# A change to a kernel

A Trainium2 kernel in Tile for eight cores. Each change is traced through the code before it is run; then its result is given, and at the end why.

## The inputs

From the reference program:

~~~python
kernel_name = 'mk_macaron_d1_jaxref_r8_0d8d45'
~~~

The reference program's inputs, by name, type and shape, before any split over the cores:

~~~text
L0_attn_x: bfloat16 [2, 1024, 128]
L0_attn_Wq: bfloat16 [128, 128]
L0_attn_Wk: bfloat16 [128, 128]
L0_attn_Wv: bfloat16 [128, 128]
L0_ffn_Wqkv: bfloat16 [6, 128, 3072]
L0_ffn_q_scale: bfloat16 [6, 64]
L0_ffn_k_scale: bfloat16 [6, 64]
L0_ffn_Wo: bfloat16 [6, 1024, 128]
L0_ffn_ln_g: bfloat16 [6, 128]
L0_ffn_ln_b: bfloat16 [6, 128]
L0_ffn_W1: bfloat16 [6, 128, 682]
L0_ffn_b1: bfloat16 [6, 682]
L0_ffn_W2: bfloat16 [6, 341, 128]
L0_ffn_b2: bfloat16 [6, 128]
~~~

## The kernel

This version passes the check below. Parts that the changes do not touch are left out, as marked.

~~~python
DEBUG=1
import contextlib
import heapq
import random
import numpy as np
from concourse import bass, mybir
from concourse.bass_isa import ReduceOp
from concourse.kernels.custom_comms.mesh import tile_mesh_allgather_device
BF = mybir.dt.bfloat16
F32 = mybir.dt.float32
I32 = mybir.dt.int32
ACT = mybir.ActivationFunctionType
ALU = mybir.AluOpType
NOSYNC = mybir.DependencyInfo(mybir.DependencyClass.NoSync, mybir.DependencyReason.DATA)
NL = 6
C = 128
HX = 36
XW = HX + 2 * C
HK = 32
W1, W2 = C - 2, HK + C + 2
HB = HK + 4
NH = 16
DI = 341
NEG = -1e30
FLOOR = 1e-36
GROUPS = [list(range(8))]
A, B = 0, 1
def input_shard_spec():
    return {}
def _host_tables():
    half = np.arange(0, 64, 2, dtype=np.float64)
    inv_freq = 1.0 / 10000.0 ** (half / 64)
    base = (half + 0.4 * 64) / (1.4 * 64)
    t = np.arange(HK + 2 * C, dtype=np.float64)
    ang = inv_freq[:, None] * t[None, :]
    zeta = base[:, None] ** ((t[None, :] - 144.0) / 16.0)
    c, s = np.cos(ang), np.sin(ang)
    tabs = [c * zeta, s * zeta, c / zeta, s / zeta]
    return np.concatenate([np.tile(a, (4, 1))[:, None, :] for a in tabs], axis=1)
def _host_masks():
    j = np.arange(C)[:, None]
    a = np.arange(C)[None, :]
    own = np.where((a - j >= 0) & (a - j <= 32), 0.0, NEG)
    a32 = np.arange(32)[None, :]
    blk = np.where(a32 <= np.arange(32)[:, None], 0.0, NEG)
    ma = np.full((4, C, 4, 160), NEG)
    ma[:, :, :, :C] = own[None, :, None, :]
    for first in range(1, 4):
        for g in range(4):
            ma[first, 32 * g : 32 * g + 32, g, C:] = blk
    mb = np.concatenate([own, np.full((C, 32), NEG)], axis=1)
    mb[96:128, C:] = blk
    return np.stack([mb, mb], axis=1), ma
class Plan:
# ... lines 55 to 59 left out
    def add(self, eng, dur, fn, deps=(), acq=(), rel=()):
        alt = eng if isinstance(eng, dict) else {eng: dur}
        self.ops.append((alt, isinstance(eng, dict), fn, [d for d in deps if d is not None], acq, rel))
        return len(self.ops) - 1
    def tails(self):
        n = len(self.ops)
        tail = [0.0] * n
        for i in range(n - 1, -1, -1):
            alt, _, _, deps, _, _ = self.ops[i]
            tail[i] += min(alt.values())
            for d in deps:
                tail[d] = max(tail[d], tail[i] + self.HOP)
        return tail
    def improve(self, iters):
        n = len(self.ops)
        tails = self.tails()
        kind, first, l = [], 0, -1
        for i in range(n):
            if l + 1 < len(self.starts) and i == self.starts[l + 1]:
                first, l = i, l + 1
            kind.append((l >= 0, i - first))
        names = sorted(set(kind))
        off = dict.fromkeys(names, 0.0)
        rnd = random.Random(1)
        def order():
            return [off[k] - t for k, t in zip(kind, tails)]
        best = self.simulate(order())[0]
        for _ in range(iters):
            ks = [rnd.choice(names) for _ in range(rnd.choice((1, 1, 2, 4)))]
            old = {k: off[k] for k in ks}
            for k in ks:
                off[k] += rnd.gauss(0, 2)
            r = self.simulate(order())
            if r is not None and r[0] <= best:
                best = r[0]
            else:
                off.update(old)
        if DEBUG: print("SPAN", best, n)
        return order()
# ... lines 99 to 200 left out
def kernel(tc, ins, outs):
# ... lines 202 to 205 left out
    def inline(name, arr, dt=F32):
        return nc.inline_tensor(np.ascontiguousarray(arr.astype(mybir.dt.np(dt))), name=name)
    n2_np = np.zeros((128, 4, 128))
    rb_np = np.zeros((128, 4, 128))
# ... lines 210 to 213 left out
    sel_np = np.zeros((128, 3, HX + C - 1))
# ... lines 215 to 217 left out
    cparts = [np.concatenate([np.eye(128), np.full((128, 128), 1.0 / 128)], axis=1), np.eye(128) - 1.0 / 128, n2_np.reshape(128, 512), rb_np.reshape(128, 512), sel_np.reshape(128, 3 * (HX + C - 1))]
    cpack_np = np.concatenate(cparts, axis=1)
    offs = np.cumsum([0] + [p.shape[1] for p in cparts])
# ... lines 221 to 225 left out
    flag_d = inline("flag_tab", np.repeat(np.array([0.0, 1.0, 1.0, 1.0])[:, None, None], 128, axis=1))
# ... lines 227 to 230 left out
    ts = nc.vector.tensor_scalar
    with contextlib.ExitStack() as st:
        const = st.enter_context(tc.tile_pool(name="const", bufs=1))
        wpool = st.enter_context(tc.tile_pool(name="weights", bufs=1))
        stg = st.enter_context(tc.tile_pool(name="stage", bufs=1))
        res = st.enter_context(tc.tile_pool(name="res", bufs=2))
        wk = st.enter_context(tc.tile_pool(name="work", bufs=1))
        wk2 = st.enter_context(tc.tile_pool(name="work2", bufs=2))
        wkg = st.enter_context(tc.tile_pool(name="workg", bufs=4))
        wkr = st.enter_context(tc.tile_pool(name="workr", bufs=8))
        wkq = st.enter_context(tc.tile_pool(name="workq", bufs=4))
        ps_a = st.enter_context(tc.tile_pool(name="ps_a", bufs=4, space=PS))
        ps_s = st.enter_context(tc.tile_pool(name="ps_s", bufs=1, space=PS))
        sbank = [ps_s.tile([128, 2, 512], F32, name=f"sb{i}") for i in range(2)]
        def psum(shape, name, dt=F32, tag="a"):
            return ps_a.tile(shape, dt, name=name, tag=tag)
        nc.scalar.preload_act_table_set("natural_log_exp_and_others")
# ... lines 248 to 257 stand in the diff
        nc.sync.dma_start(out=x_tok[0:HX, 2, :], in_=x_flat[bass.ds(halo_start, HX), :])
        cpack = const.tile([128, cpack_np.shape[1]], BF, name="cpack_b")
        nc.scalar.dma_start(out=cpack[:, 0 : offs[2]], in_=cpack_d[:, 0 : offs[2]])
        ident = cpack[:, 0:128]
        onesm = cpack[:, 128:256]
        cmat = cpack[:, offs[1] : offs[2]]
        n2sel = cpack[:, offs[2] : offs[3]].rearrange("p (g c) -> p g c", g=4)
        rbsel = cpack[:, offs[3] : offs[4]].rearrange("p (g c) -> p g c", g=4)
        sel3 = cpack[:, offs[4] : offs[5]].rearrange("p (j c) -> p j c", j=3)
        flag = const.tile([128, 1], F32, name="flag")
        nc.gpsimd.dma_start(out=flag[:], in_=flag_d[bass.ds(pid % 4, 1), :, :].rearrange("o p s -> (o p) s"))
        wqk, wv, wo, w1, w2, raw = [], [], [], [], [], [None] * NL
        for l in range(NL):
            wqk.append(wpool.tile([128, 2, 4, 2, 128], BF, name=f"wqk{l}"))
            wv.append(wpool.tile([128, 1024], BF, name=f"wv{l}"))
            wo.append(wpool.tile([128, 8, 128], BF, name=f"wo{l}"))
            w1.append(wpool.tile([128, 2, 384], BF, name=f"w1_{l}"))
            w2.append(wpool.tile([128, 3, 128], BF, name=f"w2_{l}"))
        def load_weights(l, then=lambda: None, rest=lambda: None):
            raw[l] = stg.tile([128, 2048], BF, name="wqk_raw")
            for c in (1024, 0):
                nc.sync.dma_start(out=raw[l][:, c : c + 1024], in_=ins["L0_ffn_Wqkv"][l, :, c : c + 1024])
            then()
            nc.sync.dma_start(out=wv[l][:], in_=ins["L0_ffn_Wqkv"][l, :, 2048:3072])
# ... lines 282 to 288 left out
        def prep_wqk(e, l, i, g):
            c = i * 1024 + g * 256
            (nc.vector if e == "DVE" else nc.gpsimd).tensor_copy(
                wqk[l][:, i, g, :, :].rearrange("p s (h d) -> p s h d", h=4),
                raw[l][:, c : c + 256].rearrange("p (h s d) -> p s h d", h=4, s=2),
            )
        prow = const.tile([18, 128], BF, name="prow")
        qrow = const.tile([24, 128], BF, name="qrow")
        for i, nm in enumerate(["L0_ffn_q_scale", "L0_ffn_k_scale"]):
            for hf in range(2):
                r = (i * 2 + hf) * 6
                nc.scalar.dma_start(out=qrow[r : r + 6, 0:32], in_=ins[nm][:, hf * 32 : hf * 32 + 32])
        tabs_f = wk.tile([128, 4, HK + 2 * C], F32, name="tabs_f", tag="big")
        maskb = const.tile([128, 2, 160], BF, name="maskb")
# ... lines 303 to 306 left out
        def load_rest():
            nc.sync.dma_start(out=maskb[:], in_=maskb_d[:, :, :])
            for i, nm in enumerate(["L0_ffn_b2", "L0_ffn_ln_g", "L0_ffn_ln_b"]):
                nc.sync.dma_start(out=prow[6 * i : 6 * i + 6, :], in_=ins[nm][:, :])
            nc.sync.dma_start(out=cpack[:, offs[4] :], in_=cpack_d[:, offs[4] :])
        load_weights(0, load_tables, load_rest)
        wat0 = const.tile([128, 3, 128], BF, name="wat")
        for i, nm in enumerate(["L0_attn_Wq", "L0_attn_Wk", "L0_attn_Wv"]):
            nc.sync.dma_start(out=wat0[:, i, :], in_=ins[nm][:, :])
        maska = const.tile([128, 4, 160], BF, name="maska")
        nc.gpsimd.dma_start(out=maska[:], in_=maska_d[bass.ds(pid % 4, 1), :, :, :].rearrange("o p s q -> (o p) s q"))
        b1l = const.tile([128, NL, 2, 128], BF, name="b1l")
# ... lines 319 to 322 left out
        vt = [[const.tile([128, NH, 65], BF, name=f"vt{c}{k}") for k in range(2)] for c in range(2)]
        vhs = [const.tile([128, 4, 65], BF, name=f"vh{k}") for k in range(2)]
        kfb = const.tile([128, 2, 7, HK], BF, name="kfb")
        nc.vector.memset(kfb[:], 0.0)
        xzb = const.tile([128, 640], BF, name="xz")
        nc.vector.memset(xzb[:], 0.0)
        tiny = const.tile([128, 1], F32, name="tiny")
        nc.vector.memset(tiny[:], 1e-36)
        epst = const.tile([128, 1], F32, name="epst")
# ... lines 332 to 337 left out
        lnk = const.tile([128, 1], F32, name="lnk")
        nc.vector.memset(lnk[:], float(10.0 * np.log(2.0)))
        blnsel = const.tile([128, NL, 130], BF, name="blnsel")
        nc.vector.memset(blnsel[:], 0.0)
        rs_all = const.tile([128, 2 * NL * 2, NH], F32, name="rs_all")
# ... lines 343 to 353 left out
        xt = const.tile([128, HX + 2 * C], BF, name="xt")
        for j, (o, n) in enumerate([(HX, 128), (HX + 128, 128), (0, HX)]):
            tp = psum([128, 128], "tp", BF)
            nc.tensor.transpose(tp[:, 0:n], x_tok[0:n, j, :], ident[0:n, 0:n])
            nc.vector.tensor_copy(xt[:, o : o + n], tp[:, 0:n])
        def norm_b(src):
            x = res.tile([128, XW], F32, name="x2")
            xc, y = layer_norm(src, C)
            if raw[0] is not None:
                for g in range(4):
                    for i in (1, 0):
                        prep_wqk("DVE", 0, i, g)
                raw[0] = None
            tt(x[:, HX + C :], xc[:], y[:, 0:C], op=ALU.mult)
            return x
        def plan_norm_a(add, x, src, stage):
            T = {}
            c0 = 0 if stage == 0 else HX
            n = HX + C - c0
# ... lines 373 to 375 left out
            def xsq():
                T["sq"] = wk.tile([128, HX + C], BF, name="lnsqa")
# ... lines 378 to 381 left out
            def lnv():
                T["y"] = wk.tile([128, HX + C], F32, name="rstda")
# ... lines 384 to 386 left out
            def scale():
                tt(x[:, c0 : HX + C], T["xc"][:], T["y"][:, 0:n], op=ALU.mult)
                if stage == 0:
                    ts(x[:, 0:HX], x[:, 0:HX], flag[:, 0:1], None, op0=ALU.mult)
            def exchange():
                T["ev"] = halo_send(x[:, XW - HX :])
            def receive():
                ts(x[:, 0:HX], T["ev"][:, bass.ds((vpid + 7) % 8, 1), :].rearrange("p o f -> p (o f)"), flag[:, 0:1], None, op0=ALU.mult)
            h = None
            if stage == 1:
                h = add("CC", 1.9, exchange)
                h = add("DVE", 0.1, receive, [h])
# ... lines 399 to 403 left out
            return [add("DVE", 0.35, scale, [a], rel=("a",)), h]
        x_first = norm_b(xt[:, HX + C :])
        pcol = const.tile([128, 128], F32, name="pcol")
        nqs = const.tile([128, 24], F32, name="nqs")
        bq = const.tile([128, 2, NL], F32, name="bq")
        aqs = const.tile([128, 24], F32, name="aqs")
        bqb = const.tile([128, NL], BF, name="bqb")
        mrow = const.tile([NL, 1], F32, name="mrow")
        mdiag = const.tile([128, NL], BF, name="mdiag")
        def plan_params(add, st8):
# ... lines 414 to 420 left out
            def scales():
                nc.vector.tensor_copy(pcol[:, 64:88], t["q"][:, 0:24])
                ts(nqs[:], pcol[:, 64:88], -1.0, None, op0=ALU.mult)
            a = add("DVE", 0.25, repeat)
            a = add("PE", 0.1, turn_scales, [a], acq=("a",))
            sc = st8["scales"] = add("DVE", 0.2, scales, [a], rel=("a",))
# ... lines 427 to 429 left out
            def columns():
                nc.vector.tensor_copy(pcol[:, 0:18], t["p"][:, 0:18])
                for l in range(NL):
                    nc.vector.tensor_copy(blnsel[:, l, 34:35], pcol[:, 12 + l : 13 + l])
            def pairs():
# ... lines 435 to 437 left out
                tt(bqb[:], bq[:, 0, :], bq[:, 1, :], op=ALU.mult)
            def rows():
                t["m"] = psum([128, 128], "pt", BF)
                nc.tensor.transpose(t["m"][0:NL, :], bqb[:], ident)
            def largest():
                nc.vector.tensor_reduce(mrow[:], t["m"][0:NL, :], axis=mybir.AxisListType.X, op=ALU.max)
                nc.vector.memset(mdiag[:], 0.0)
                ts(mdiag[0:NL, :], ident[0:NL, 0:NL], mrow[:, 0:1], None, op0=ALU.mult)
            def spread():
                t["b"] = psum([128, NL], "pmb")
                mm(t["b"][:], lhsT=ones[:], rhs=mdiag[:], start=True, stop=True)
            def bound():
                nc.vector.tensor_reduce(shift[:, 0:1], t["b"][:], axis=mybir.AxisListType.X, op=ALU.max)
                ts(shift[:, 1:2], shift[:, 0:1], 300.0 / 8, None, op0=ALU.is_gt)
                ts(shift[:, 2:3], shift[:, 0:1], -1.03, 70.0 / 8, op0=ALU.mult, op1=ALU.add)
                tt(shift[:, 3:4], shift[:, 2:3], shift[:, 1:2], op=ALU.mult)
                ts(maska[:], maska[:], shift[:, 3:4], None, op0=ALU.add)
                ts(maskb[:], maskb[:], shift[:, 3:4], None, op0=ALU.add)
                nc.vector.memset(maskb[0:1, :, C:160], float(np.log(FLOOR) / 8))
            a = add("PE", 0.1, turn, [st8["dma_mask"]], acq=("a",))
            c = add("DVE", 0.7, columns, [a], rel=("a",))
            a = add("DVE", 0.2, pairs, [sc])
            a = add("PE", 0.1, rows, [a], acq=("a",))
            a = add("DVE", 0.4, largest, [a], rel=("a",))
            a = add("PE", 0.1, spread, [a], acq=("a",))
# ... lines 463 to 476 stand in the diff
            for j in range(3):
                mm(pb[l, part][:], lhsT=blnsel[:, l, 2 - j : 130 - j], rhs=w1[l][:, part, j * 128 : j * 128 + 128], start=(j == 0), stop=(j == 2))
        def prep_bias_add(l, part):
            nc.vector.tensor_copy(b1l[32:64, l, part, :], pb[l, part][32:64, :])
        tabs, tabb = [None] * NL, [None] * NL
        def new_tab(l):
            tabs[l] = const.tile([128, 2, 2, 2, HK + 2 * C], BF, name=f"tab{l}")
            tabb[l] = const.tile([128, 2, 2, HB], BF, name=f"tabb{l}")
        def prep_tab(e, l, i, k):
            r = (2 * i + (1 if k in (1, 3) else 0)) * 6 + l
            sc = nqs[:, r : r + 1] if k == 3 else pcol[:, 64 + r : 65 + r]
            dst, src = tabs[l][:, k // 2, i, k % 2, :], tabs_f[:, 2 * i + k // 2, :]
            if e == "ACT":
                nc.scalar.activation(dst, src, ACT.Copy, scale=sc)
            else:
                ts(dst, src, sc, None, op0=ALU.mult)
        def prep_tabb(l):
            nc.gpsimd.tensor_copy(tabb[l][:, :, :, 0 : HK + 2], tabs[l][:, :, 1, :, C:W2])
            nc.gpsimd.tensor_copy(tabb[l][:, :, :, HK + 2 :], tabs[l][:, :, 0, :, W2 - 2 : W2])
        def filler(tag):
            t = psum([128, 512], "fill", tag=tag)
            mm(t[:], lhsT=ident, rhs=cpack[:, 0:512], start=True, stop=True)
        BUFS = {"a": 4, "s0": 1, "s1": 1, "qk": 4, "sq": 2, "rot": 2, "rota": 8, "qf": 4, "rps": 4, "on": 4, "aTs": 4}
        def copy(e, dst, src):
            {"ACT": nc.scalar.copy, "DVE": nc.vector.tensor_copy, "POOL": nc.gpsimd.tensor_copy}[e](dst, src)
        def either(n):
            return {"ACT": 0.05 + n / 1200, "DVE": 0.09 + n / 960}
        ok = const.tile([128, 1], F32, name="ok")
        ok_all = const.tile([128, 8, 1], F32, name="ok_all")
        okc = const.tile([128, 1], BF, name="okc")
        cnti = const.tile([1, 1], I32, name="cnti")
        def first_pass(stage, safe):
            return stage == 0 and not safe
        def build(stage, x, src, safe):
            pl = Plan(BUFS)
            add = pl.add
# ... lines 513 to 521 stand in the diff
            def lo(e, c0, n):
                copy(e, st8["xs"][0:64, c0 : c0 + n], x[0:64, c0 + HX - HK : c0 + HX - HK + n])
            def hi(e, c0, n):
                copy(e, st8["xs"][64:128, c0 : c0 + n], x[64:128, c0 + HX - HK - 1 : c0 + HX - HK - 1 + n])
            na = plan_norm_a(add, x, src, stage)
            for c, c0, n in ((B, W2, W1), (A, 0, W2)):
                st8["xs", c] = [add({"DVE": 0.15}, None, lambda e, c0=c0, n=n, h=h: h(e, c0, n), [f] + (na if c == A else [])) for h in (lo, hi)]
            for l in range(NL):
                pl.starts.append(len(pl.ops))
                plan_layer(pl, add, st8, stage, l, safe)
            if stage == 1 and not safe:
# ... lines 533 to 539 stand in the diff
                    with tc.collective(replica_groups=GROUPS, shared_outs=[ok_all[:]], sems=1) as cc:
                        inc = cc.remote_dma_broadcast_einops(ok_all[:], ok[:], remote_sem=cc.sems[0], repeat="R p f -> S p R f")
                        cc.wait_inc(cc.sems[0], inc, acquire=[ok_all[:]])
                def count():
                    nc.vector.tensor_reduce(okc[:], ok_all[:].rearrange("p r o -> p (r o)"), axis=mybir.AxisListType.X, op=ALU.min)
                def total():
                    st8["cnt"] = psum([1, 1], "cnt")
                    mm(st8["cnt"][:], lhsT=okc[:], rhs=ones[:, 0:1], start=True, stop=True)
                def whole():
                    nc.vector.tensor_copy(cnti[:], st8["cnt"][:])
                a = add("DVE", 1.4, in_range, st8["norms"])
                a = add("CC", 3.0, tell, [a])
# ... lines 552 to 558 stand in the diff
        def plan_layer(pl, add, st8, stage, l, safe):
            par = l % 2
            T = {}
            def begin():
                T["x"], T["xs"] = st8["x"], st8["xs"]
                T["x1"] = res.tile([128, XW], F32, name="x1")
# ... lines 565 to 575 stand in the diff
                return T["xs"][:, HK + c * C : HK + c * C + C]
            def plan_project(c):
                w = W1 if c == B else C
                wh = HB if c == B else HK
                t0 = W2 if c == B else HK
                o_dep = st8["xs", c] + [b0]
                h_dep = st8["xs", A] + [b0]
                last_n2 = st8.get(("done", l - 1)) if c == B else None
                adds = []
                for g in range(4):
                    def proj(g=g):
                        pt = T["pt", c, g] = psum([128, 2, 2, w], "proj", tag="a")
                        for i in range(2):
                            for s in range(2):
                                mm(pt[:, i, s, :], lhsT=wqk[l][:, i, g, s, :], rhs=T["xs"][:, t0 : t0 + w], start=True, stop=True)
                    def evac(e, g=g):
                        T["qk", c, g] = wkg.tile([128, 2, 2, w], BF, name="qk")
                        copy(e, T["qk", c, g][:], T["pt", c, g][:])
                    def sq(e, g=g):
                        q = T["sq", c, g] = wk2.tile([128, 2, 2, w], BF, name="sq")
                        if e == "ACT":
                            nc.scalar.activation(q[:], T["qk", c, g][:], ACT.Square)
                        else:
                            tt(q[:], T["qk", c, g][:], T["qk", c, g][:], op=ALU.mult)
                    def n2(g=g):
                        if g == 0:
                            T["n2", c] = psum([128, 2 * w + wh], "n2")
                        for s in range(2):
                            mm(T["n2", c][:, 0 : 2 * w], lhsT=n2sel[:, g, :], rhs=T["sq", c, g][:, :, s, :], start=(g == 0 and s == 0), stop=(g == 3 and s == 1))
                    def rot(g=g):
                        p = T["rot", c, g] = wk2.tile([128, 2, 4, w], BF, name="rot")
                        tt(
                            p[:],
                            T["qk", c, g][:].rearrange("p i s t -> p (i s) t").unsqueeze(1).broadcast_to([128, 2, 4, w]),
                            tabs[l][:, :, :, :, t0 : t0 + w].rearrange("p j i s t -> p j (i s) t"),
                            op=ALU.mult,
# ... lines 612 to 620 left out
                    d = add({"ACT": 0.48, "DVE": 0.335}, None, sq, [b], acq=("sq",))
                    last_n2 = add("PE", 0.27, n2, [d, last_n2] + ([st8["dma_n2"]] if first_pass(stage, safe) else []), acq=("a",) if g == 0 else (), rel=("sq",))
                    e = add("DVE", 0.6, rot, [b, d] + wdep.get("t", []), acq=("rot",), rel=("qk",))
                    adds.append(add("POOL", 1.1, addp, [e], acq=("rota",), rel=("rot",)))
                def projh():
                    ph = T["ph", c] = psum([128, 4, 2, wh], "projh", tag="a")
                    for g in range(4):
                        for s in range(2):
                            if c == A:
                                mm(ph[:, g, s, :], lhsT=wqk[l][:, 1, g, s, :], rhs=T["xs"][:, 0:HK], start=True, stop=True)
                            else:
                                mm(ph[:, g, s, 0 : HK + 2], lhsT=wqk[l][:, 1, g, s, :], rhs=T["xs"][:, C:W2], start=True, stop=True)
                                mm(ph[:, g, s, HK + 2 :], lhsT=wqk[l][:, 0, g, s, :], rhs=T["xs"][:, W2 - 2 : W2], start=True, stop=True)
                def khev(e):
                    T["kh", c] = wk.tile([128, 4, 2, wh], BF, name=f"kh{c}")
                    copy(e, T["kh", c][:], T["ph", c][:])
                def sqh():
                    T["sqh", c] = wk.tile([128, 4, 2, wh], BF, name=f"sqh{c}")
                    tt(T["sqh", c][:], T["kh", c][:], T["kh", c][:], op=ALU.mult)
                def n2h():
                    for g in range(4):
                        for s in range(2):
                            mm(T["n2", c][:, 2 * w :], lhsT=n2sel[:, g, :], rhs=T["sqh", c][:, g, s, :], start=(g == 0 and s == 0), stop=(g == 3 and s == 1))
                def roth():
                    q = T["roth", c] = wk.tile([128, 2, 4, 2, wh], BF, name=f"roth{c}")
                    for j in range(2):
                        tab = tabs[l][:, j, 1, :, 0:HK] if c == A else tabb[l][:, j, :, :]
                        tt(q[:, j, :, :, :], T["kh", c][:], tab.unsqueeze(1).broadcast_to([128, 4, 2, wh]), op=ALU.mult)
# ... lines 649 to 653 left out
                d = add("DVE", 0.2, sqh, [b])
                n2h_op = add("PE", 0.14, n2h, [d, last_n2])
                def ln():
                    T["lnt", c] = wk.tile([128, 2 * w + wh], F32, name=f"lnt{c}")
                    nc.scalar.activation(T["lnt", c][:], T["n2", c][:], ACT.Ln, scale=float(2.0**20), bias=tiny[:, 0:1])
# ... lines 659 to 661 left out
                def clamp():
                    ts(T["rb", c][:], T["rb", c][:], 1e12, None, op0=ALU.min)
                f = add("ACT", 0.385, ln, [n2h_op, st8["eload"]], rel=("a",))
                f = add("ACT", 0.43, ex, [f])
                f = add("DVE", 0.145, clamp, [f])
                e = add("DVE", 0.41, roth, [b] + wdep.get("tb" if c == B else "t", []))
# ... lines 668 to 672 left out
                def kfh():
                    if c == A:
                        T["kfh", c] = wk2.tile([128, 2, 4, HK], BF, name="kfh")
                    tt(T["kfh", c][:] if c == A else kfb[:, :, 3:7, :], T["pah", c][:, :, :, 0:HK].rearrange("p g s t -> p s g t"), T["rph", c][:, :, 0:HK].unsqueeze(1).broadcast_to([128, 2, 4, HK]), op=ALU.mult)
                    if c == B:
                        for i in range(2):
                            k = HK + 2 - 2 * i
                            tt(T["qf", c][:, :, i, :, 0:2], T["pah", c][:, :, :, k : k + 2], T["rph", c][:, :, k : k + 2].unsqueeze(2).broadcast_to([128, 4, 2, 2]), op=ALU.mult)
                r = add("PE", 0.07, rph, [f], acq=("a",))
                hop_ = r
                for g in range(4):
# ... lines 684 to 686 left out
                    def rps(e, g=g):
                        T["rps", c, g] = wkg.tile([128, 2, w], BF, name="rps")
                        copy(e, T["rps", c, g][:], T["rp", c, g][:])
                    def mul(g=g):
                        if c == B:
# ... lines 692 to 697 left out
                        tt(q, T["pa", c, g][:], T["rps", c, g][:].unsqueeze(2).broadcast_to([128, 2, 2, w]), op=ALU.mult)
                    r = add("PE", 0.13, rp, [f], acq=("a",))
                    r = add(either(256), None, rps, [r], acq=("rps",), rel=("a",))
                    mult[c, g] = add("DVE", 0.335, mul, [r, adds[g]], acq=("qf",) if c == A else (), rel=("rota", "rps"))
                kfh_op[c] = add("DVE", 0.335 if c == A else 0.55, kfh, [hop_, ah] + ([mult[c, 0]] if c == B else []), rel=("a",))
            def plan_v(c, deps):
                vd = []
                for hf in range(2):
                    def vmm(hf=hf):
                        T["pv", c, hf] = psum([128, 8, 64], "vps", tag="a")
                        mm(T["pv", c, hf][:], lhsT=own(c), rhs=wv[l][:, hf * 512 : hf * 512 + 512], start=True, stop=True)
                    def vev(e, hf=hf):
                        copy(e, vt[c][par][:, hf * 8 : hf * 8 + 8, 0:64], T["pv", c, hf][:])
# ... lines 711 to 713 left out
            def xz():
                nc.gpsimd.tensor_copy(xzb[:].rearrange("p (g c) -> p g c", c=160)[:, :, 0:HK], T["xs"][:, 0:HK].unsqueeze(1).broadcast_to([128, 4, HK]))
            def vhmm():
                T["pvh"] = psum([128, 4, 64], "vhps", tag="a")
                for g in range(4):
                    mm(T["pvh"][:], lhsT=xzb[:, g * C : g * C + C], rhs=wv[l][:, g * 256 : g * 256 + 256], start=(g == 0), stop=(g == 3))
            def vhev(e):
                copy(e, vhs[par][:, :, 0:64], T["pvh"][:])
            plan_project(B)
            plan_project(A)
            a_dep = st8["xs", A] + [b0]
            a_dep = a_dep + ([st8["dma_wv"]] if first_pass(stage, safe) else [])
            plan_v(A, a_dep)
            plan_v(B, a_dep + st8["xs", B])
# ... lines 728 to 730 left out
            vready[B] = vready[B] + vready[A]
            vready[A] = vready[A] + [vhd]
            idx = (stage * NL + l) * 2
            exps, dones, fdeps = [], {}, {}
            def plan_scores(c, gp, hp):
                def scores():
# ... lines 737 to 739 left out
                    qk = [T["qf", B][:, g] if c == B else T["qf", A, g] for g in groups]
                    for i in range(2):
                        mm(sb[:, i, 0:320], lhsT=ident, rhs=maska[:, 2 * gp : 2 * gp + 2, :] if c == A else maskb[:], start=True, stop=False)
                    for s in range(2):
                        for k, g in enumerate(groups):
                            for i, r, pos in heads:
                                kf = T["kfh", A][r, s, :, :] if c == A else kfb[r, s, g : g + 4, :]
# ... lines 747 to 751 left out
                def ex_true_max():
                    for i in range(2):
# ... lines 754 to 759 left out
                        nc.scalar.activation(pbuf[c][:, 2 * hp + i, 2 * gp : 2 * gp + 2, 0:160], t[:, 0, :, :], ACT.Exp, scale=8.0)
                def ex():
                    if safe:
                        return ex_true_max()
                    nc.scalar.activation(
                        pbuf[c][:, 2 * hp : 2 * hp + 2, 2 * gp : 2 * gp + 2, 0:160],
# ... lines 766 to 769 left out
                a = add("PE", 0.95, scores, [mult[c, 2 * gp], mult[c, 2 * gp + 1], kfh_op[c], st8.get("sp")], acq=(f"s{hp}",), rel=("qf", "qf") if c == A and hp == 1 else ())
# ... lines 771 to 773 left out
            def plan_values(c, g, e):
                def values():
                    o = T["o", c, g] = psum([128, 4, 65], "o")
                    if c == A:
                        mm(o[:], lhsT=tinyl[:], rhs=tinyr[:], start=True, stop=False)
                    for h in range(4):
                        mm(o[:, h, :], lhsT=pbuf[c][:, h, g, 0:C], rhs=vt[c][par][:, 4 * g + h, :], start=c == B, stop=False)
                        mm(o[:, h, :], lhsT=pbuf[c][:, h, g, C:256], rhs=vhs[par][:, h, :] if c == A else vt[A][par][:, 4 * g + h, :], start=False, stop=c == B or h == 3)
                def norm():
                    o = T["o", c, g]
                    rs = rs_all[:, idx + c, 4 * g : 4 * g + 4]
                    nc.vector.reciprocal(rs.unsqueeze(2), o[:, :, 64:65])
                    T["on", c, g] = wkg.tile([128, 4, 64], BF, name="on")
                    tt(T["on", c, g][:], o[:, :, 0:64], rs.unsqueeze(2).broadcast_to([128, 4, 64]), op=ALU.mult)
# ... lines 788 to 790 left out
                        nc.tensor.transpose(tp[:, q, :], T["on", c, g][:, 2 * q : 2 * q + 2, :].rearrange("p a d -> p (a d)"), ident)
                def tev(e):
                    T["aT", c, g] = wkg.tile([128, 2, C], BF, name="aTs")
                    copy(e, T["aT", c, g][:], T["tp", c, g][:])
# ... lines 795 to 801 left out
                b = add("DVE", 0.56, norm, [a], acq=("on",), rel=("a",))
# ... lines 803 to 805 left out
                st8["mix", c] = add("PE", 0.14, mix, [b, st8.get(("mix", c)) if g else dones.get(B)], acq=("a",) if g == 0 else (), rel=("aTs",))
            def plan_done(c):
                o = HX + c * C
                def lo():
                    tt(T["xf"][0:64, o - 2 : o - 2 + C], T["x"][0:64, o : o + C], T["yo", c][0:64, :], op=ALU.add)
                def hi():
                    n = C if c == A else C - 1
                    tt(T["xf"][64:128, o - 1 : o - 1 + n], T["x"][64:128, o : o + n], T["yo", c][64:128, 0:n], op=ALU.add)
                def done():
                    tt(T["x1"][:, o : o + C], T["x"][:, o : o + C], T["yo", c][:], op=ALU.add)
                d = [st8["mix", c]]
                fdeps[c] = [add("DVE", 0.21, lo, d), add("DVE", 0.21, hi, d)]
                dones[c] = add("DVE", 0.21, done, d + fdeps[c], rel=("a",))
            es = {(c, gp): [plan_scores(c, gp, hp) for hp in range(2)] for c in (B, A) for gp in range(2)}
            for c in (B, A):
# ... lines 821 to 823 left out
                if c == B:
                    def exchange():
                        T["ev"] = halo_send(T["x1"][:, XW - HX :])
                    def receive():
                        ev = T["ev"][:, bass.ds((vpid + 7) % 8, 1), :].rearrange("p o f -> p (o f)")
                        ts(T["x1"][:, 0:HX], ev, flag[:, 0:1], None, op0=ALU.mult)
                        for r, k in ((slice(0, 64), 2), (slice(64, 128), 1)):
                            nc.gpsimd.tensor_copy(T["xf"][r, 0 : HX - k], T["x1"][r, k if k == 2 else 1 : HX])
                    hx = add("CC", 1.9, exchange, [dones[B]])
                    hrec = add("DVE", 0.45, receive, [hx])
            st8["done"] = dones[B]
            up, dn, every_row = slice(0, 64), slice(64, 128), slice(0, 128)
            e_dep = st8["eload"]
            split = HX + C - 1
            for c, c0, c1, deps in ((B, split, XW - 2, fdeps[B]), (A, 0, split, fdeps[A] + fdeps[B] + [hrec])):
                n = c1 - c0
                def xcm(c=c, c0=c0, n=n):
                    T["xc", c] = psum([128, n], "xc")
                    mm(T["xc", c][:], lhsT=cmat, rhs=T["xf"][:, c0 : c0 + n], start=True, stop=True)
# ... lines 843 to 853 left out
                def scale(c=c, c0=c0, n=n):
                    nc.vector.scalar_tensor_tensor(T["xn"][:, c0 : c0 + n], T["xc", c][:], pcol[:, 6 + l : 7 + l], T["rstd", c][:], op0=ALU.mult, op1=ALU.mult)
# ... lines 856 to 858 left out
                def w1m(part, c=c, c0=c0, c1=c1):
                    for j in range(3):
                        mm(T["w1", c, part][:, j, :], lhsT=w1[l][:, part, j * 128 : j * 128 + 128], rhs=T["xn"][:, c0:c1], start=False, stop=(j == 2))
# ... lines 862 to 864 left out
                def ht(c=c, n=n):
                    T["ht", c] = wk.tile([128, 3, n], BF, name=f"ht{c}")
                    tt(T["ht", c][:], T["w1", c, 0][:], T["gl", c][:], op=ALU.mult)
# ... lines 868 to 871 left out
                def out_cols(dst, r, k, t0, t1, c=c, c0=c0):
                    y0 = t0 + HX - 2 - c0
                    nc.vector.scalar_tensor_tensor(dst[r, t0 + k : t1 + k], T["y2", c][r, y0 : y0 + t1 - t0], pcol[r, l : l + 1], T["x1"][r, t0 + HX : t1 + HX], op0=ALU.add, op1=ALU.add)
                def x_lo(c=c, f=out_cols):
                    f(T["xs2"], up, HK, *((-HK, C + 1) if c == A else (C + 1, 2 * C)))
                def x_hi(c=c, f=out_cols):
                    f(T["xs2"], dn, HK + 1, *((-HK - 1, C + 1) if c == A else (C + 1, 2 * C - 1)))
                    if c == A:
                        ts(T["xs2"][dn, HK : HK + 1], T["xs2"][dn, HK : HK + 1], flag[dn, 0:1], None, op0=ALU.mult)
                def x_full(c=c, f=out_cols):
                    f(T["x2"], every_row, HX, *((0, C + 1) if c == A else (C + 1, 2 * C)))
                a = add("PE", 0.1, xcm, deps, acq=("a",))
                a = add("ACT", 0.19, xsq, [a])
                a = add("PE", 0.1, var, [a], acq=("a",))
                a = add("ACT", 0.28, lnv, [a, e_dep], rel=("a",))
                ev_ = add("ACT", 0.23, exv, [a])
                sc_ = add("DVE", 0.3, scale, [ev_], rel=("a",))
                gl_op = add("ACT", 1.28, lambda: nc.scalar.preload_act_table_set("gelu_and_others"), (exps if c == B else []) + [ev_])
                wb = [ev_, st8.get(("b", l))]
                g0 = add("PE", 0.05 + 3 * n / 1950, lambda f=w1b: f(1), wb, acq=("a",))
                g_ = add("PE", 0.05 + 3 * n / 1950, lambda f=w1m: f(1), [sc_, g0])
                g_ = add("ACT", 0.08 + n * 3 / 1200, gelu, [g_, gl_op], rel=("a",))
                e_dep = add("ACT", 1.28, lambda: nc.scalar.preload_act_table_set("natural_log_exp_and_others"), [g_])
                p0 = add("PE", 0.05 + 3 * n / 1950, lambda f=w1b: f(0), wb + [g0], acq=("a",))
# ... lines 896 to 902 stand in the diff
            if first_pass(stage, safe) and l + 1 < NL:
                plan_prep(add, st8, l + 1, [dones[B]])
        def plan_prep(add, st8, l, deps, tab=None):
            w = {}
            for g in range(4):
                w[g] = [] if l == 0 else [add({"DVE": 0.14, "POOL": 0.35}, None, lambda e, i=i, g=g: prep_wqk(e, l, i, g), deps) for i in (1, 0)]
            tb0 = add("SP", 0.0, lambda: new_tab(l), deps + [st8["scales"]])
            w["t"] = [add({"DVE": 0.28, "ACT": 0.4}, None, lambda e, i=i, k=k: prep_tab(e, l, i, k), [tb0, tab]) for i in (1, 0) for k in range(4)]
            w["tb"] = [add("POOL", 0.35, lambda: prep_tabb(l), w["t"])]
            b_ = []
            for part in range(2):
                a = add("PE", 0.2, lambda part=part: prep_bias_mm(l, part), deps + [st8["sp"]], acq=("a",))
                b_.append(add("DVE", 0.2, lambda part=part: prep_bias_add(l, part), [a], rel=("a",)))
            w["all"] = sum((w[g] for g in range(4)), [])
            st8["w", l] = w
            st8["b", l] = add("SP", 0.0, lambda: None, b_)
        def halo_send(src):
            ev = wk.tile([128, 8, HX], F32, name="halo_all")
            with tc.collective(replica_groups=GROUPS, shared_outs=[ev[:]], sems=1) as cc:
                inc = cc.remote_dma_broadcast_einops(ev[:], src, remote_sem=cc.sems[0], repeat="R p f -> S p R f")
                cc.wait_inc(cc.sems[0], inc, acquire=[ev[:]])
            return ev
        def once(shape, dt, name):
            if name not in made:
                made[name] = const.tile(shape, dt, name=name)
            return made[name]
        def forward(safe):
# ... lines 930 to 936 stand in the diff
                mm(pw[:], lhsT=wat0[:, 0, :], rhs=wat0[:, 1, :], start=True, stop=True)
                nc.vector.tensor_copy(wqkm[:], pw[:])
# ... lines 939 to 946 stand in the diff
            every = wk.tile([128, 8, 2 * C], BF, name="every", tag="big")
            tile_mesh_allgather_device(tc, every[:], mine[:], "R p f -> S p R f", replica_groups=GROUPS)
            gb = [pbuf[c][:].rearrange("p h g q -> p (h g q)").rearrange("p (n q) -> p n q", n=4) for c in range(2)]
            kfl = gb[0][:, 0, :]
            nc.vector.tensor_copy(kfl.rearrange("p (r f) -> p r f", r=4), every[:, bass.ds(vpid & 4, 4), :])
            qT = once([128, 2 * C], BF, "qT")
            pq = psum([128, 2 * C], "pq")
            mm(pq[:], lhsT=wqkm[:], rhs=mine[:], start=True, stop=True)
            nc.vector.tensor_copy(qT[:], pq[:])
            vg = gb[0][:, 1, :].rearrange("p (a b) -> p a b", a=8)
            for t in (1, 0):
                for hf in range(2):
                    mm(sbank[t][:, hf, :], lhsT=qT[:, t * 128 : (t + 1) * 128], rhs=kfl[:, hf * 512 : (hf + 1) * 512], start=True, stop=True)
            mx = [once([128, 4], F32, f"mx{t}") for t in range(2)]
            sm = [once([128, 4], F32, f"sm{t}") for t in range(2)]
            for t in (1, 0):
                for hf in range(2):
                    nc.vector.tensor_reduce(mx[t][:, 2 + hf : 3 + hf], sbank[t][:, hf, :], axis=mybir.AxisListType.X, op=ALU.max)
                tt(mx[t][:, 0:1], mx[t][:, 2:3], mx[t][:, 3:4], op=ALU.max)
                ts(mx[t][:, 1:2], mx[t][:, 0:1], -1.0, None, op0=ALU.mult)
# ... lines 967 to 971 left out
            for hf in range(2):
# ... lines 973 to 975 left out
                nc.scalar.copy(vg[:, hf * 4 : hf * 4 + 4, :].rearrange("p a b -> p (a b)"), pv[:])
            for t in (1, 0):
                nc.vector.reciprocal(sm[t][:, 1:2], sm[t][:, 0:1])
                tp = psum([128, 8, 128], "tpg", BF)
                for j in range(8):
                    nc.tensor.transpose(tp[:, j, :], pg[t][:, j * 128 : (j + 1) * 128], ident)
                nc.vector.tensor_copy(ptb[t][:, 0:4, :], tp[:, 0:4, :])
                nc.scalar.copy(ptb[t][:, 4:8, :], tp[:, 4:8, :])
                og = psum([128, C], "og")
                for j in range(8):
                    mm(og[:], lhsT=ptb[t][:, j, :], rhs=vg[:, j, :], start=(j == 0), stop=(j == 7))
                on = once([128, C], BF, f"on{t}")
                ts(on[:], og[:], sm[t][:, 1:2], float(1.0 / np.sqrt(128.0)), op0=ALU.mult, op1=ALU.mult)
                nc.tensor.transpose(att[:, t, :], on[:], ident)
            x2f = once([128, 2 * C], F32, "x2f")
            x2fb = once([128, 2 * C], BF, "x2fb")
            for t in (1, 0):
                tt(x2f[:, t * C : t * C + C], x1f[:, t * C : t * C + C], att[:, t, :], op=ALU.add)
                nc.vector.tensor_copy(x2fb[:, t * C : t * C + C], x2f[:, t * C : t * C + C])
            for c in range(2):
# ... lines 996 to 1002 stand in the diff
            fot = once([128, 2, 128], BF, "fot")
            nc.vector.tensor_copy(fot[:], fo[:])
            every3 = wk.tile([128, 8, 256], BF, name="every3", tag="big")
            tile_mesh_allgather_device(tc, every3[:], fot[:].rearrange("p a d -> p (a d)"), "R p f -> S p R f", replica_groups=GROUPS)
            ofl = out[:, :, :].rearrange("b n d -> (b n) d").rearrange("(r p) d -> p r d", p=128)
            e3 = every3[:].rearrange("p r (a d) -> p (r a) d", a=2)
            for i, eng in enumerate((nc.sync, nc.scalar)):
                eng.dma_start(out=ofl[:, 8 * i : 8 * i + 8], in_=e3[:, 8 * i : 8 * i + 8])
        forward(False)
        good = nc.values_load(cnti[:], min_val=0, max_val=128)
        with tc.If(good < 128):
            nc.vector.memset(maskb[0:1, :, C:160], NEG)
            forward(True)
~~~

## The check

Each version is built for the chip and then run in the instruction-level simulator with its race detector on. The run must end, and the outputs must be finite and agree with the reference within bounds. A version can fail by a data race, a semaphore race, a deadlock, NaN or inf, wrong values, a read of memory that it has not written, or a refusal by the build. The simulator fills memory that was never written with NaN and refuses most reads of bytes that still belong to an earlier tile. Tile gives a tile its slot at its first write; tiles of one tag take their slots in the order in which the code first writes them, while other ready work may be reordered; a deadlock over slots is found when the kernel is built.

## Change 1, to the kernel above

~~~diff
--- before.py
+++ after.py
@@ -248,10 +248,17 @@
         pbuf = [const.tile([128, 4, 4, 256], BF, name=f"pb{c}") for c in range(2)]
         made = {}
         def empty_columns(c):
-            (nc.gpsimd if c == A or made else nc.vector).memset(pbuf[c][:, :, :, 160:256], 0.0)
-            (nc.gpsimd if c == A or made else nc.vector).memset(pbuf[c][0:1, :, :, 160:256], FLOOR)
+            (nc.gpsimd if c == A or made else nc.vector).memset(pbuf[c][:, :, :, 160:256], FLOOR)
         for c in range(2):
             empty_columns(c)
+        ones = const.tile([128, 128], BF, name="ones")
+        nc.vector.memset(ones[:], 1.0)
+        tinyl = const.tile([128, 128], BF, name="tinyl")
+        nc.vector.memset(tinyl[:], 0.0)
+        nc.vector.memset(tinyl[0:1, :], float(np.sqrt(FLOOR)))
+        tinyr = const.tile([128, 4, 65], BF, name="tinyr")
+        nc.vector.memset(tinyr[:], 0.0)
+        nc.vector.memset(tinyr[0:1, :, 64:65], float(np.sqrt(FLOOR)))
         x_tok = const.tile([128, 3, 128], BF, name="x_tok")
         halo_start = ((pid + 7) % 8) * 256 + (256 - HX)
         nc.sync.dma_start(out=x_tok[:, 0:2, :], in_=x_flat[bass.ds(pid * 256, 256), :].rearrange("(a p) d -> p a d", p=128))
@@ -463,14 +470,6 @@
             a = add("DVE", 1.0, bound, [a] + [st8["dma_mask"]], rel=("a",))
             return add("SP", 0.0, lambda: None, [a, c])
         shift = const.tile([128, 4], F32, name="shift")
-        ones = const.tile([128, 128], BF, name="ones")
-        nc.vector.memset(ones[:], 1.0)
-        tinyl = const.tile([128, 128], BF, name="tinyl")
-        nc.vector.memset(tinyl[:], 0.0)
-        nc.vector.memset(tinyl[0:1, :], float(np.sqrt(FLOOR)))
-        tinyr = const.tile([128, 4, 65], BF, name="tinyr")
-        nc.vector.memset(tinyr[:], 0.0)
-        nc.vector.memset(tinyr[0:1, :, 64:65], float(np.sqrt(FLOOR)))
         pb = {}
         def prep_bias_mm(l, part):
             pb[l, part] = psum([128, 128], "pb", tag="a")
@@ -513,9 +512,9 @@
             st8 = {"x": x, "eload": None, "done": None}
             def first():
                 st8["xs"] = wk2.tile([128, HK + 2 * C], BF, name="xs")
-            f = add("SP", 0.0, first)
+            f = st8["f"] = add("SP", 0.0, first)
             if first_pass(stage, safe):
-                for nm, t in (("raw", 0.3), ("n2", 1.5), ("tab", 3.0), ("wv", 4.0), ("mask", 5.5)):
+                for nm, t in (("raw", 0.1), ("n2", 0.5), ("tab", 2.0), ("wv", 3.0), ("mask", 3.5)):
                     st8["dma_" + nm] = add("DMA" + nm, t, lambda: None)
                 st8["sp"] = plan_params(add, st8)
                 plan_prep(add, st8, 0, [st8["dma_raw"]], st8["dma_tab"])
@@ -533,7 +532,7 @@
                 def in_range():
                     t = wk.tile([128, 2, 2 * NL * 2 * NH], F32, name="in_range", tag="big")
                     rs = rs_all[:].rearrange("p a b -> p (a b)")
-                    ts(t[:, 0, :], rs, 1e30, None, op0=ALU.is_lt)
+                    ts(t[:, 0, :], rs, 1e27, None, op0=ALU.is_lt)
                     nc.vector.scalar_tensor_tensor(t[:, 1, :], rs, 1e-30, t[:, 0, :], op0=ALU.is_gt, op1=ALU.mult)
                     nc.vector.tensor_reduce(ok[:], t[:, 1, :], axis=mybir.AxisListType.X, op=ALU.min)
                 def tell():
@@ -552,7 +551,7 @@
                 a = add("DVE", 0.1, count, [a])
                 a = add("PE", 0.1, total, [a], acq=("a",))
                 add("DVE", 0.1, whole, [a], rel=("a",))
-            best = [-t for t in pl.tails()] if safe else pl.improve(300)
+            best = [-t for t in pl.tails()] if safe else pl.improve(10)
             with tc.manual_schedule(engines={mybir.EngineType.PE, mybir.EngineType.Activation, mybir.EngineType.DVE, mybir.EngineType.Pool}):
                 pl.run(best, filler)
             return st8["x"]
@@ -565,11 +564,12 @@
                 T["x2"] = res.tile([128, XW], F32, name="x2")
                 T["xn"] = wk.tile([128, XW - 2], BF, name="xn")
                 T["xf"] = wk.tile([128, XW - 2], BF, name="xf")
-                st8["x"], st8["xs"] = T["x2"], wk2.tile([128, HK + 2 * C], BF, name="xs")
-                T["xs2"] = st8["xs"]
+                st8["x"] = T["x2"]
+                if l + 1 < NL:
+                    st8["xs"] = T["xs2"] = wk2.tile([128, HK + 2 * C], BF, name="xs")
                 if first_pass(stage, safe) and l + 1 < NL:
                     load_weights(l + 1)
-            b0 = add("SP", 0.0, begin, [st8["done"]] + st8["xs", A] + st8["xs", B] if l == 0 else [st8["done"]])
+            b0 = add("SP", 0.0, begin, [st8["f"]] + st8["xs", B] if l == 0 else [st8["done"]])
             wdep = st8.get(("w", l), {})
             mult, kfh_op, vready = {}, {}, {}
             def own(c):
@@ -896,7 +896,7 @@
                 p_ = add("PE", 0.05 + 3 * n / 1950, lambda f=w1m: f(0), [sc_, p0])
                 h_ = add("DVE", 0.08 + n * 3 / 960, ht, [g_, p_], rel=("a",))
                 y_ = add("PE", n * 3 / 1950, y2, [h_], acq=("a",))
-                st8["xs", c] = [add("DVE", 0.08 + n / 960, x_lo, [y_]), add("DVE", 0.08 + n / 960 + (0.1 if c == A else 0), x_hi, [y_])]
+                st8["xs", c] = [] if l == NL - 1 else [add("DVE", 0.08 + n / 960, x_lo, [y_]), add("DVE", 0.08 + n / 960 + (0.1 if c == A else 0), x_hi, [y_])]
                 add("DVE", 0.08 + n / 960, x_full, [y_] + st8["xs", c], rel=("a",))
             st8["eload"] = e_dep
             st8["done", l] = dones[A]
@@ -930,7 +930,10 @@
             x = norm_b(xt[:, HX + C :]) if safe else x_first
             x = build(0, x, xt, safe)
             x1f = once([128, 2 * C], F32, "x1f")
-            nc.vector.scalar_tensor_tensor(x1f[:], x[:, HX:], 0.5, xt[:, HX:], op0=ALU.mult, op1=ALU.add)
+            xb1 = once([128, 2 * C], BF, "xb1")
+            for dst in (xb1, x1f):
+                for t0, t1 in ((C + 1, 2 * C), (0, C + 1)):
+                    nc.vector.scalar_tensor_tensor(dst[:, t0:t1], x[:, HX + t0 : HX + t1], 0.5, xt[:, HX + t0 : HX + t1], op0=ALU.mult, op1=ALU.add)
             wqkm, wvt = once([128, 128], BF, "wqkm"), once([128, 128], BF, "wvt")
             if not safe:
                 pw = psum([128, 128], "pw")
@@ -939,8 +942,6 @@
                 pw = psum([128, 128], "pw", BF)
                 nc.tensor.transpose(pw[:], wat0[:, 2, :], ident)
                 nc.vector.tensor_copy(wvt[:], pw[:])
-            xb1 = once([128, 2 * C], BF, "xb1")
-            nc.vector.tensor_copy(xb1[:], x1f[:])
             mine = once([128, 2 * C], BF, "mine")
             xc, y = layer_norm(xb1[:], 2 * C)
             tt(mine[:], xc[:], y[:, 0 : 2 * C], op=ALU.mult)
@@ -996,7 +997,8 @@
                 empty_columns(c)
             x = build(1, norm_b(x2fb[:, C:]), x2fb, safe)
             fin = once([128, 2 * C], BF, "fin")
-            nc.vector.scalar_tensor_tensor(fin[:], x[:, HX:], 0.5, x2f[:], op0=ALU.mult, op1=ALU.add)
+            for t0, t1 in ((C + 1, 2 * C), (0, C + 1)):
+                nc.vector.scalar_tensor_tensor(fin[:, t0:t1], x[:, HX + t0 : HX + t1], 0.5, x2f[:, t0:t1], op0=ALU.mult, op1=ALU.add)
             fo = psum([128, 2, 128], "fo", BF)
             for t in range(2):
                 nc.tensor.transpose(fo[:, t, :], fin[:, t * 128 : (t + 1) * 128], ident)
~~~

### Trace

1. The hunks in order.
 - `empty_columns` writes FLOOR on all 128 partitions of `pbuf[c][..., 160:256]`, in place of zeros plus FLOOR in row 0.
 - `ones`, `tinyl` and `tinyr` move up in pool `const`, and the later copies go.
 - `f` is also stored as `st8["f"]`, and the five DMA time estimates shrink.
 - `in_range` compares `rs` with 1e27 instead of 1e30.
 - `pl.improve(300)` becomes `pl.improve(10)`.
 - `begin` makes the next `xs` tile (pool `work2`, 2 slots) only for `l + 1 < NL`. For `l == 0`, `b0` now waits for `[st8["f"]] + st8["xs", B]`, without `st8["xs", A]`.
 - In the last layer `x_lo` and `x_hi` are not scheduled.
 - `x1f`, `xb1` and `fin` are computed in two column ranges, and `xb1` straight from its sources.

2. Floor columns. `values` uses `lhsT=pbuf[c][:, h, g, C:256]`, so tile columns 160 to 255 are queries 32 to 127 of the cross-chunk product. Does FLOOR on 128 rows change the answer? The denominator gains at most 128e-36 = 1.28e-34 instead of 1e-36. With `rs` below 1e27 the denominator exceeds 1e-27, so the share is about 1.3e-7. A larger `rs` makes `ok` 0, so the `good < 128` branch reruns with `forward(True)`. The rows of `vt` and `vhs` are operands of the same matmul either way. The write is a bf16 memset of SBUF on DVE or Pool, which is legal. This closes.

3. Moved constants. `ones`, `tinyl` and `tinyr` are each written by memset at their new place, before any use in `plan_params`, `total` or `values`. Names and shapes are the same, and each has one definition left. This closes.

4. DMA estimates and `improve(10)`. The DMA pseudo-engine operations carry `lambda: None`. Their times shape the emitted order, and the true waits on the loaded tiles come from Tile's dependencies. Fewer search steps give another order but keep the listed `deps`. These are harmless as long as the new order can get its pool slots and the listed `deps` cover everything that a closure needs when it is called, which step 5 takes up for the changed dependency.

5. The `b0` dependency. `first` sets `st8["xs"]` to tile X0. The copies are:
 `copy(e, st8["xs"][0:64, c0 : c0 + n], x[...])` in `lo`, and likewise in `hi`.
 They look up `st8["xs"]` when the closure is called, not when it is added. `begin` of layer 0 does `T["x"], T["xs"] = st8["x"], st8["xs"]`, then, since 0 + 1 < 6, `st8["xs"] = T["xs2"] = wk2.tile(...)`, tile X1. Question: can `begin` be called before the copies of chunk A?
 The old list held `st8["xs", A]`, so both A copies came before the swap. The new list holds only `f` and the two B copies. No other listed dependency ties `begin` to the A copies, and the A copies have `[f] + na`, which does not name `b0` either.

6. Which comes first in the schedule? The B copies depend on `f` alone, so they are ready one hop after time 0 and cost 0.15 each on DVE. `begin` costs 0.0 on the pseudo-engine SP, so it is ready at about 0.3 plus hops.
 The A copies need `na`, whose first member is the DVE `scale` of 0.35, at the end of `plan_norm_a`. In stage 0 that chain includes `xsq`, `lnv` and further operations partly left out, so it spans several engines. In stage 1, `na` also holds `receive`, after `exchange` at 1.9.
 At stage 1, then, A is ready after 1.9 and `begin` at about 0.3. The body of `pl.run` is left out, but operations are handed to it with a priority order from `improve` or `tails`, and the early-ready `begin` comes first under any order by simulated time. Ten trials of random offsets do not bring a copy ahead of its 1.9 exchange.

7. Consequence by hand, layer 0. The copy arguments are `(B, W2, W1)` and `(A, 0, W2)`, with W2 = 32 + 128 + 2 = 162 and W1 = 126.
 - The B copies write X0 columns 162 to 287.
 - `begin` sets `T["xs"]` = X0 and `st8["xs"]` = X1.
 - The A copies, called next, write columns 0 to 161 of X1.
 - X0 columns 0 to 161 get no writer. `x_lo` and `x_hi` of layer 0 write `T["xs2"]`, which is X1.

8. Readers of X0. B's `proj` reads `T["xs"][:, t0 : t0 + w]` from 162, which is written. A's `proj` has t0 = HK = 32 and w = 128, so it reads columns 32 to 159. B's `projh` reads `T["xs"][:, C:W2]`, columns 128 to 161. A's `projh` and `xz` read 0 to 31. `own(c)` reads from `HK + c * C`. All these land in the unwritten part. Does waiting for `st8["xs", A]` in `o_dep` and `h_dep` save them? No: that wait is satisfied by writes to X1, a different slot of the two.
 In the first stage, X0 is the first tile of tag `xs`, so its slot held nothing earlier and the bytes are as the simulator filled them, never written. The fault is met in the first pass.

9. Slots of `xs`. X0 is first written by the B copies and X1 by the A copies. Layer 1's tile needs X0's slot back, after layer 0's reads, none of which depends on a layer 1 write. No cycle of waits follows from the printed lines. The build may go through.

10. Last layer. With l = 5, `begin` does not set `T["xs2"]`, and `x_lo` and `x_hi`, its only users, are not added. `st8["xs", c]` is `[]`, and `x_full` depends on `[y_] + []`. The next `build` makes a fresh `st8`. This closes.

11. Split outputs. Columns 129 to 255 and 0 to 128 cover all 256 of `x1f`, `xb1` and `fin`. Each `scalar_tensor_tensor` is a DVE operation on SBUF operands, with fp32 or bf16 output, and the conversion of `xb1` is now direct. The old `tensor_copy` into `xb1` was the only line removed, and `layer_norm(xb1[:], 2 * C)` still follows the writes. This closes.

12. Weighing. Steps 2, 3, 10 and 11 close, and step 9 gives no deadlock. Steps 5 to 8 leave one fault: `begin` swaps `st8["xs"]` before A's copies resolve it, so layer 0 projects columns of X0 that nobody wrote. The one unseen link is the emission order in `pl.run`. The fault appears in stage 0, before any output exists. The same bytes would show as NaN if only values were checked, but the first thing met is a matmul reading unwritten SBUF. The forecast is failure by a read of memory never written, with NaN as the near alternative.

Verdict before the run: it reads memory that it has not written, or goes out of bounds (chance of passing: 9 in 100).

### Result

The version read memory that it had not written, or went out of bounds.

~~~text
concourse.bass_interp.WorkerFailure: Worker process crashed during simulation: 1 (exit code 1), 2 (exit code 1), 3 (exit code 1), 4 (exit code 1), 5 (exit code 1), 6 (exit code 1), 7 (exit code 1), 8 (exit code 1)
Worker 1 raised RuntimeError: Attempt to read data for sbuf tensor xs_293 (id: 81) accessed memory that's uninitialized
(The other workers' errors are in this exception's `raised`, and on stderr.)
~~~

## Trying a fix

Steps 5 to 8 found this fault: the unwritten `xs_293` is likely layer 0's tile, missing columns 0 to 161. Restoring `st8["xs", A]` in `b0` would also cure it, but would undo the earlier start; the copies need the first tile under a key that `begin` never reassigns.

~~~diff
--- before.py
+++ after.py
@@ -512,5 +512,5 @@
             st8 = {"x": x, "eload": None, "done": None}
             def first():
-                st8["xs"] = wk2.tile([128, HK + 2 * C], BF, name="xs")
+                st8["xs"] = st8["xs_in"] = wk2.tile([128, HK + 2 * C], BF, name="xs")
             f = st8["f"] = add("SP", 0.0, first)
             if first_pass(stage, safe):
@@ -520,7 +520,7 @@
                 plan_prep(add, st8, 0, [st8["dma_raw"]], st8["dma_tab"])
             def lo(e, c0, n):
-                copy(e, st8["xs"][0:64, c0 : c0 + n], x[0:64, c0 + HX - HK : c0 + HX - HK + n])
+                copy(e, st8["xs_in"][0:64, c0 : c0 + n], x[0:64, c0 + HX - HK : c0 + HX - HK + n])
             def hi(e, c0, n):
-                copy(e, st8["xs"][64:128, c0 : c0 + n], x[64:128, c0 + HX - HK - 1 : c0 + HX - HK - 1 + n])
+                copy(e, st8["xs_in"][64:128, c0 : c0 + n], x[64:128, c0 + HX - HK - 1 : c0 + HX - HK - 1 + n])
             na = plan_norm_a(add, x, src, stage)
             for c, c0, n in ((B, W2, W1), (A, 0, W2)):
~~~

Both A copies now fill columns 0 to 161 of the tile that layer 0 reads, whenever `begin` runs, and `o_dep`, `h_dep` and `a_dep` place the A readers behind them. The operation list and the tile count stay as they were, so the order that already built should build again. The remaining risk is a second fault hidden behind the early read, in the shorter search's order or in the left-out lines; it looks small. Chance of passing: 86 in 100.

The patched version passed the check.

The run bears out that binding the copies to the first tile removes the unwritten read; the patched version was not run on a chip. The patch cures the fault with the listed `deps` unchanged, so it gives up nothing of the change. Layer 0's `b0` still waits for `st8["xs", B]`, a wait that the patched copies no longer need. No run tested the change's other hunks alone.

## Why change 1 failed

The rule comes from the code: `lo` and `hi` look up `st8["xs"]` when they are called, so a rebinding of that entry must come after them, or they must hold the tile under an entry that nothing rebinds. Before the change, `st8["xs", A] + st8["xs", B]` in layer 0's `b0` kept all four copies ahead of `begin`. A chip would be harmed: the matmuls would multiply whatever those SBUF bytes held, while the real columns sat in another tile.

The trace in hindsight. The forecast was right. Step 5 decided it, by setting the lookup at call time against the shortened `b0` list; steps 7 and 8 carried it to the unwritten columns. Two side remarks are too wide: in step 8, `own(B)` reads columns 160 to 287, so only its columns 160 and 161 are unwritten; in step 11, the `tensor_copy` into `xb1` is the only operation dropped, but the diff also removes and replaces the old `x1f` and `fin` lines and moves `xb1 = once(...)`. Step 6 rested on the left-out body of `pl.run` and part of `plan_norm_a`, so the emission order was inferred from durations; the patched version, which passes with the same listed `deps`, bears that order out. Step 8 placed the fault in the first pass, which the message's `uninitialized` fits. The failing run also settles that the build goes through, as step 9 expected. The patched version keeps the hunks of steps 2, 3, 10 and 11 as they are, which agrees with those steps but tests none of the hunks alone.

To carry over. When a scheduled kernel drops a dependency, check every closure that looks up a shared entry such as `st8["xs"]` at call time: the dropped edge may have been what kept the lookup ahead of a rebinding.
